# A change to a kernel

A Trainium2 kernel in raw Bass. Each change is traced through the code before it is run; then its result is given, and at the end why.

## The inputs

From the reference program:

~~~python
kernel_name = 'mk_macaron_d2_jaxref_r8_7d0402'
~~~

The reference program's inputs, by name, type and shape:

~~~text
L0_attn_x: float32 [8, 256, 128]
L0_attn_ln_scale: float32 [128]
L0_attn_ln_bias: float32 [128]
L0_attn_W_hidden: float32 [128, 512]
L0_attn_b_hidden: float32 [512]
L0_attn_W_qk: float32 [128, 128]
L0_attn_b_qk: float32 [128]
L0_attn_os_weight: float32 [2, 128]
L0_attn_os_bias: float32 [2, 128]
L0_attn_W_out: float32 [256, 128]
L0_attn_b_out: float32 [128]
L0_ffn_norm_scale: float32 [128]
L0_ffn_w_router: float32 [8, 128]
L0_ffn_w_up: float32 [8, 512, 128]
L0_ffn_w_down: float32 [8, 128, 256]
L1_attn_wq: float32 [128, 64]
L1_attn_bq: float32 [64]
L1_attn_wk: float32 [128, 64]
L1_attn_bk: float32 [64]
L1_attn_wv: float32 [128, 128]
L1_attn_bv: float32 [128]
L1_attn_wo: float32 [128, 128]
L1_attn_bo: float32 [128]
L1_ffn_norm_scale: float32 [128]
L1_ffn_w_router: float32 [8, 128]
L1_ffn_w_up: float32 [8, 704, 128]
L1_ffn_w_down: float32 [8, 128, 352]
~~~

## The kernel

This version passes the check below. Parts that the changes do not touch are left out, as marked.

~~~python
import concourse.bass as bass
from concourse import mybir
from contextlib import ExitStack
F32 = mybir.dt.float32
F32R = mybir.dt.float32r
BF16 = mybir.dt.bfloat16
I32 = mybir.dt.int32
ALU = mybir.AluOpType
ACT = mybir.ActivationFunctionType
AX = mybir.AxisListType
P = 128
NT = 512
TB = NT // P
NB = 4
E = 8
SEQ = 256
HID = 256
HIDDEN = (256, 352)
HCOLS = (256, 384)
HEADS, F, G = 16, 4, 8
LAYER = (0, 0, 1, 1)
BIAS = 2 * HID + 2 * P
HUGE = 3.0e38
GROUPS = [[0], [1], [2], [3]]
NG = len(GROUPS)
GROUP_OF = [g for b in range(NB) for g in range(NG) if b in GROUPS[g]]
TILES = [(2 * NT * len(g) + E * (P - 1)) // P for g in GROUPS]
CH = [TB * len(g) for g in GROUPS]
STEPS = sum(TILES)
START = [[s * STEPS + sum(TILES[:g]) for g in range(NG)] for s in range(4)]
SLOTS = 4 * STEPS
PHASE = [(s, g) for s in range(4) for g in range(NG) for _ in range(TILES[g])]
ROUNDS = [(s, g, a, min(4, TILES[g] - a)) for s in range(4) for g in range(NG) for a in range(0, TILES[g], 4)]
ROUND_AT = [START[s][g] + a - 2 for s, g, a, n in ROUNDS]
ROUND_OF = [r for r, (s, g, a, n) in enumerate(ROUNDS) for _ in range(n)]
LOAD_AT = [t - 2 for t in ROUND_AT]
STORE = 3
GATHER = 4
COMBINE = 9
T_AT = (9, None, 9, None)
R_AT = (21, 21, 25, None)
SCATTER = 11
LEAD = 41
SPAN = 60
FIRST_SLOT = -21
END_SLOT = SLOTS + 14
T_STAGES = ([(j,) for j in range(4, 16)],
            [(j,) for j in range(4, 16)] + [(16, 17), (18, 19), (20,), (21,)])
def end_of(s, b):
    g = GROUP_OF[b]
    return START[0][g] - LEAD if s < 0 else START[s][g] + TILES[g]
def chains(t):
    return [(s, b, t - end_of(s, b)) for s in range(-1, 4) for b in range(NB) if 0 <= t - end_of(s, b) < SPAN]
def t_stages(s, o):
    stages = T_STAGES[s // 2]
    return stages[o - T_AT[s]] if 0 <= o - T_AT[s] < len(stages) else ()
def route_at(s):
    return R_AT[0] if s < 0 else R_AT[s]
S2_TURN = {}
for t_ in range(FIRST_SLOT, END_SLOT):
    for r_ in range(len(ROUNDS)):
        if ROUND_AT[r_] == t_:
            S2_TURN["rows", r_] = len(S2_TURN) + 1
    for s_, b_, o_ in chains(t_):
        if s_ < 3:
            for name_, at_ in (("z", 5), ("score", 6), ("rank", 9)):
                if o_ == route_at(s_) + at_ and (name_ != "rank" or b_ == GROUPS[GROUP_OF[b_]][-1]):
                    S2_TURN[name_, s_ + 1, b_] = len(S2_TURN) + 1
UP_TURN = []
for n_, (s_, g_) in enumerate(PHASE):
    UP_TURN += [(n_, "both")] if LAYER[s_] == 0 else [(n_, "gate"), (n_, "up")]
UP_BANK = {turn: q for q, turn in enumerate(UP_TURN)}
class Links:
    def __init__(self, eng, sem):
        self.eng, self.sem, self.n = eng, sem, 0
    def __call__(self, ins):
        self.n += 1
        ins.then_inc(self.sem, 1)
        self.eng.wait_ge(self.sem, self.n)
def after(eng, sem, count):
    if count > 0:
        eng.wait_ge(sem, count)
def macaron(nc, x, up0, down0, up1, down1a, down1b, router, norm, att0_w, att0_qk, att0_out, att0_cols,
            att1_w, att1_out, bias_rows, out):
    ctx = ExitStack()
    with ctx:
        def sb(name, cols, dt=F32, rows=P):
            return ctx.enter_context(nc.sbuf_tensor(name, [rows, cols], dt))
        def sem(name):
            return ctx.enter_context(nc.semaphore(name))
        def bank(name):
            return ctx.enter_context(nc.psum_tensor(name, [P, NT], F32))
        upH = [sb(f"up{l}_hi", E * 2 * HIDDEN[l], F32R) for l in range(2)]
        upL = [sb(f"up{l}_lo", E * 2 * HIDDEN[l], F32R) for l in range(2)]
        dn0 = sb("down0", E * 2 * P)
        dn1a = sb("down1_a", E * 2 * P)
        dn1b = sb("down1_b", E * P)
        stage = sb("weight_stage", 2 * NT)
        X = sb("x_res", NB * NT)
        Z = sb("rms_out", NB * NT)
        xg = [sb(f"rows{i}", NT) for i in range(4)]
        xgH = [sb(f"rows_hi{i}", NT, F32R) for i in range(2)]
        xgL = [sb(f"rows_lo{i}", NT, F32R) for i in range(2)]
        hid = [sb(f"hidden{i}", 3 * P) for i in range(3)]
        hT = [sb(f"hidden_T{i}", 3 * P) for i in range(2)]
        ysb = [sb(f"y_tile{i}", P) for i in range(8)]
        gath = [sb(f"y_rows{i}", 2 * NT) for i in range(2)]
        region = sb("attention", 8 * NT)
        R = [region[:, i * NT:(i + 1) * NT] for i in range(8)]
        xT = sb("attn_xT", NT)
        spare = sb("spare", 2)
        a_st = sb("a_stats", TB * 6)
        a_mv = sb("a_meanvar", TB * 2)
        a_ve = sb("a_var", TB)
        a_rs = sb("a_rstd", TB)
        kden = sb("k_den", TB * 64)
        den = sb("den", TB * HEADS)
        rden = sb("rden", TB * HEADS)
        zT = sb("z_T", NT)
        b_st = sb("b_stats", TB * 6)
        b_mv = sb("b_meanvar", TB * 2)
        b_ve = sb("b_var", 2 * TB)
        b_rs = sb("b_rstd", 2 * TB)
        b_mul = sb("b_skip_mul", TB)
        b_add = sb("b_skip_add", TB)
        sc = sb("scores", TB * E)
        m1 = sb("top1", TB)
        m2 = sb("top2", TB)
        pm = sb("pick", TB)
        e1 = sb("is_max", TB * E)
        rest = sb("rest", TB * E)
        lg = sb("logits", TB * (E + 1))
        th = sb("tanh", TB * (E + 1))
        thn = sb("one_minus", TB * (E + 1))
        wsum = sb("w_sum", TB)
        w1 = [sb(f"w_first{b}", TB) for b in range(NB)]
        w2 = [sb(f"w_second{b}", TB) for b in range(NB)]
        pick = [sb(f"picked{g}", CH[g] * 2 * E) for g in range(NG)]
        chosen = [sb(f"chosen{g}", (CH[g] + 1) * E, BF16) for g in range(NG)]
        JT = max(CH)
        over_tile = sb("over_tile", E * JT)
        n_tiles = sb("n_tiles", E)
        end_tile = sb("end_tile", E)
        base = sb("base", E)
        row_of = sb("row_of", max(CH) * E)
        row_pick = sb("row_pick", max(CH) * 2 * E)
        pos_f = sb("rows_of_f", 2 * max(CH))
        pos = [sb(f"rows_of{g}", CH[g] * 2, I32) for g in range(NG)]
        is_end = sb("is_end", max(TILES) * E)
        eid_f = sb("expert_f", max(TILES))
        eid = [sb(f"expert{g}", TILES[g], I32) for g in range(NG)]
        ident = sb("ident", P)
        ones = sb("ones", P)
        tri = sb("tri", P)
        before_me = sb("before_me", P)
        before_b = sb("before_b", P, BF16)
        ones_b = sb("ones_b", P, BF16)
        mhalf = sb("minus_half", 2 * TB)
        row1 = sb("minus_row1", 1, rows=2)
        onesR = sb("ones_r", P, F32R, rows=2)
        prio = sb("priority", TB * E)
        tile_no = sb("tile_no", max(TILES) * E)
        tile_rows = sb("tile_rows", E * JT)
        zeros = sb("zeros", NT)
        brows = sb("bias_rows", BIAS, F32R, rows=2)
        bias_v, bias_o0, bias_qkv, bias_o1 = (brows[:, a:z] for a, z in ((0, HID), (HID, HID + P), (HID + P, 2 * HID + P), (2 * HID + P, BIAS)))
        wr = sb("router", 2 * E)
        wn = sb("norm", 2)
        w_hid = sb("a0_hidden", 2 * HID)
        w_qk = sb("a0_qk", P)
        w_o0 = sb("a0_out", 2 * P)
        cols0 = sb("a0_cols", 9)
        w_qkv = sb("a1_qkv", 2 * P)
        w_o1 = sb("a1_out", P)
        U = [bank(f"up_gate{i}") for i in range(3)]
        HY = [bank(f"hid_y{i}") for i in range(2)]
        S = [bank(f"side{i}") for i in range(3)]
        xg_d = [nc.dram_tensor(f"rows_dram{g}", [TILES[g] * P, P], F32, kind="Internal").ap() for g in range(NG)]
        y_d = [nc.dram_tensor(f"y_dram{g}", [TILES[g] * P, P], F32, kind="Internal").ap() for g in range(NG)]
        x_loaded = [sem(f"x_loaded{b}") for b in range(NB)]
        norm_loaded = sem("norm_loaded")
        small_loaded = sem("small_loaded")
        up0_loaded = [sem(f"up0_loaded{i}") for i in range(8)]
        stage_loaded = [sem(f"stage_loaded{i}") for i in range(2)]
        bias_loaded = sem("bias_loaded")
        down_loaded = sem("down_loaded")
        down1_loaded = sem("down1_loaded")
        zero_stored = [sem(f"zero_stored{g}") for g in range(NG)]
        scattered = [sem(f"scattered{g}") for g in range(NG)]
        rows_loaded = [sem(f"rows_loaded{i}") for i in range(4)]
        y_stored = [sem(f"y_stored{i}") for i in range(8)]
        gathered = [sem(f"gathered{b}") for b in range(NB)]
        out_stored = sem("out_stored")
        zeros_ready = sem("zeros_ready")
        consts, const_base, const_pe = sem("consts"), sem("const_base"), sem("const_pe")
        split_hi, split_lo = sem("split_hi"), sem("split_lo")
        bias_hi, bias_split = sem("bias_hi"), sem("bias_split")
        rows_T, rows_hi, s2_free = sem("rows_T"), sem("rows_hi"), sem("s2_free")
        gate_done, up_done = sem("gate_done"), sem("up_done")
        silu_done, mult_done = sem("silu_done"), sem("mult_done")
        hT_done, hT_copied = sem("hT_done"), sem("hT_copied")
        down_done, y_done = sem("down_done"), sem("y_done")
        x_done, combined = sem("x_done"), sem("combined")
        ln1_var, ln1_rstd = sem("ln1_var"), sem("ln1_rstd")
        yn_ready, ynT_ready, xT_ready = sem("yn_ready"), sem("ynT_ready"), sem("xT_ready")
        proj_ready, proj_used = sem("proj_ready"), sem("proj_used")
        qk_ready, sim_ready, relu_ready, sq_ready = sem("qk_ready"), sem("sim_ready"), sem("relu_ready"), sem("sq_ready")
        av_ready, og_ready, ao_ready = sem("av_ready"), sem("og_ready"), sem("ao_ready")
        qkv_ready, min_ready, v_ready, exp_ready = sem("qkv_ready"), sem("min_ready"), sem("v_ready"), sem("exp_ready")
        phi_ready, kv_ready, kcum_ready, den_used = sem("phi_ready"), sem("kv_ready"), sem("kcum_ready"), sem("den_used")
        cum_ready, cum_used = sem("cum_ready"), sem("cum_used")
        att_ready, attT_ready, attT_used = sem("att_ready"), sem("attT_ready"), sem("attT_used")
        b_var, b_rstd, z_ready, skip_done = sem("b_var"), sem("b_rstd"), sem("z_ready"), sem("skip_done")
        zT_ready, score_ready, d_ready, th_ready = sem("zT_ready"), sem("score_ready"), sem("d_ready"), sem("th_ready")
        chosen_ready, rank_ready, pos_ready, eid_ready = sem("chosen_ready"), sem("rank_ready"), sem("pos_ready"), sem("eid_ready")
        dve_link = sem("dve_link")
        def xs(t, b, at=0, n=NT):
            return t[:, b * NT + at:b * NT + at + n]
        def tiles(ap, cols=P):
            return ap.rearrange("p (t c) -> p t c", c=cols)
        def over(ap, n):
            return ap.unsqueeze(2).to_broadcast([ap.shape[0], ap.shape[1], n])
        def last_of(b):
            return b == GROUPS[GROUP_OF[b]][-1]
        def gidx(s, g):
            return NG * s + g + 1
        up0_pieces = [(up0[:, i * NT:(i + 1) * NT], upH[0][:, i * NT:(i + 1) * NT], upL[0][:, i * NT:(i + 1) * NT]) for i in range(8)]
        up1_pieces = [(up1[:, i * NT:(i + 1) * NT], upH[1][:, i * NT:(i + 1) * NT], upL[1][:, i * NT:(i + 1) * NT]) for i in range(11)]
        def piece_at(t):
            n, rem = divmod(t - 8, 4)
            return n if rem == 0 and 0 <= n < len(up1_pieces) else None
        HI_AT = {-20: (0, 1), -17: (2, 3), -14: (4, 5), -12: (6, 7)}
        LO_AT = {-17: (0, 1), -16: (2, 3), -9: (4, 5), -8: (6, 7)}
        block = ctx.enter_context(nc.Block())
        @block.sync
        def _(sp):
            def load_x(b):
                sp.dma_start(tiles(xs(X, b)), x[b * NT:(b + 1) * NT, :].rearrange("(t p) d -> p t d", p=P)).then_inc(x_loaded[b], 16)
            def load_stage(n):
                after(sp, split_lo, 8 + n - 1)
                sp.dma_start(stage[:, n % 2 * NT:(n % 2 + 1) * NT], up1_pieces[n][0]).then_inc(stage_loaded[n % 2], 16)
            def store_zeros(g):
                view = xg_d[g].rearrange("(p t) d -> p t d", p=P)
                for a in range(0, TILES[g], 4):
                    n = min(4, TILES[g] - a)
                    sp.dma_start(view[:, a:a + n, :], tiles(zeros[:, 0:n * P])).then_inc(zero_stored[g], 16)
            load_x(0)
            sp.dma_start(wn[:, :], norm).then_inc(norm_loaded, 16)
            sp.dma_start(wr[:, :], router).then_inc(norm_loaded, 16)
            for i in range(8):
                sp.dma_start(R[i], up0_pieces[i][0]).then_inc(up0_loaded[i], 16)
                if i == 3:
                    sp.wait_ge(zeros_ready, 1)
                    store_zeros(0)
            load_x(1)
            sp.dma_start(dn0[:, :], down0).then_inc(down_loaded, 16)
            load_x(2)
            load_x(3)
            sp.dma_start(stage[0:2, 0:BIAS], bias_rows).then_inc(bias_loaded, 16)
            for dst, src in ((w_hid, att0_w), (w_qk, att0_qk), (w_o0, att0_out), (cols0, att0_cols), (w_qkv, att1_w), (w_o1, att1_out)):
                sp.dma_start(dst[:, :], src).then_inc(small_loaded, 16)
            for g in range(1, NG):
                store_zeros(g)
            def load_rows(r):
                s, g, a, n = ROUNDS[r]
                sp.wait_ge(scattered[g], 16 * 2 * CH[g] * (s + 1))
                if r >= 4:
                    sp.wait_ge(s2_free, S2_TURN["rows", r - 4])
                sp.dma_start(tiles(xg[r % 4][:, 0:n * P]), xg_d[g][a * P:(a + n) * P, :].rearrange("(t p) d -> p t d", p=P)).then_inc(rows_loaded[r % 4], 16)
            def slot(t):
                n = t - STORE
                if 0 <= n < SLOTS:
                    s, g = PHASE[n]
                    a = n - START[s][g]
                    sp.wait_ge(y_done, n + 1)
                    sp.dma_start(y_d[g][a * P:(a + 1) * P, :], ysb[n % 8][:, :]).then_inc(y_stored[n % 8], 16)
                for r in range(len(ROUNDS)):
                    if LOAD_AT[r] == t:
                        load_rows(r)
                if piece_at(t + 4) is not None:
                    if piece_at(t + 4) == 0:
                        sp.wait_ge(bias_split, 1)
                    load_stage(piece_at(t + 4))
                if t == 52:
                    sp.dma_start(dn1a[:, :], down1a).then_inc(down1_loaded, 16)
                    sp.wait_ge(consts, 1)
                    sp.dma_start(dn1b[0:96, :], down1b).then_inc(down1_loaded, 16)
                for s, b, o in chains(t):
                    if s == 3 and o == COMBINE:
                        sp.wait_ge(x_done, NB * 3 + b + 1)
                        sp.dma_start(out[b * NT:(b + 1) * NT, :].rearrange("(t p) d -> p t d", p=P), tiles(xs(X, b))).then_inc(out_stored, 16)
            for t in range(FIRST_SLOT, END_SLOT):
                slot(t)
            sp.wait_ge(out_stored, 16 * NB)
        @block.gpsimd
        def _(pool):
            pool.memset(zeros[:, :], 0.0).then_inc(zeros_ready, 1)
            pool.memset(dn1b[:, :], 0.0)
            for i in range(3):
                last = pool.memset(hid[i][:, 2 * P:3 * P], 0.0)
            last.then_inc(consts, 1)
            pool.memset(ident[:, :], 0.0).then_inc(const_base, 1)
            pool.memset(tri[:, :], 1.0).then_inc(const_base, 1)
            pool.memset(before_me[:, :], 1.0).then_inc(const_base, 1)
            pool.memset(row1[:, :], -1.0).then_inc(const_base, 1)
            pool.memset(ones[:, :], 1.0)
            pool.memset(ones_b[:, :], 1.0)
            pool.memset(mhalf[:, :], -0.5)
            for e in range(E):
                pool.memset(tiles(prio[:, :], E)[:, :, e:e + 1], float(E - e))
            for j in range(max(TILES)):
                pool.memset(tile_no[:, j * E:(j + 1) * E], float(j))
            for j in range(JT):
                pool.memset(tiles(tile_rows[:, :], JT)[:, :, j:j + 1], float(j * P))
            for g in range(NG):
                last = pool.memset(chosen[g][:, CH[g] * E:(CH[g] + 1) * E], 0.0)
            last.then_inc(consts, 1)
            pool.wait_ge(const_base, 4)
            pool.affine_select(out=ident[:, :], in_=ident[:, :], compare_op=ALU.not_equal, fill=1.0, base=0,
                               pattern=[[-1, P]], channel_multiplier=1).then_inc(consts, 1)
            pool.affine_select(out=row1[:, :], in_=row1[:, :], compare_op=ALU.is_gt, fill=0.0, base=0,
                               pattern=[[0, 1]], channel_multiplier=1).then_inc(consts, 1)
            pool.affine_select(out=tri[:, :], in_=tri[:, :], compare_op=ALU.is_ge, fill=0.0, base=0,
                               pattern=[[1, P]], channel_multiplier=-1).then_inc(consts, 1)
            pool.affine_select(out=before_me[:, :], in_=before_me[:, :], compare_op=ALU.is_gt, fill=0.0, base=0,
                               pattern=[[1, P]], channel_multiplier=-1).then_inc(consts, 1)
            pool.wait_ge(consts, 6)
            pool.tensor_copy(before_b[:, :], before_me[:, :]).then_inc(const_pe, 1)
            def route(s1, b, o):
                k = NB * s1 + b + 1
                g = GROUP_OF[b]
                if o == 2:
                    pool.wait_ge(b_var, k)
                    pool.tensor_tensor(b_rs[:, :], b_ve[:, :], mhalf[:, :], ALU.pow).then_inc(b_rstd, 1)
                c = o - SCATTER
                if last_of(b) and 0 <= c < CH[g]:
                    if c == 0:
                        pool.wait_ge(pos_ready, gidx(s1, g))
                        if s1 == 0:
                            pool.wait_ge(zero_stored[g], 16 * ((TILES[g] + 3) // 4))
                    for at in (2 * c, 2 * c + 1):
                        pool.indirect_dma_start(out=xg_d[g], out_offset=bass.IndirectOffsetOnAxis(ap=pos[g][:, at:at + 1], axis=0),
                                                in_=xs(Z, GROUPS[g][c // TB], c % TB * P, P), in_offset=None,
                                                bounds_check=TILES[g] * P - 1, oob_is_err=False).then_inc(scattered[g], 16)
            def gather(s, b, o):
                g = GROUP_OF[b]
                c = o - GATHER
                if 0 <= c < TB:
                    if c == 0:
                        end = START[s][g] + TILES[g]
                        for n in range(end - 8, end):
                            pool.wait_ge(y_stored[n % 8], 16 * (n // 8 + 1))
                        after(pool, combined, NB * s + b - 1)
                    i = TB * GROUPS[g].index(b) + c
                    for k2 in range(2):
                        at = 2 * i + k2
                        pool.indirect_dma_start(out=gath[b % 2][:, (TB * k2 + c) * P:(TB * k2 + c + 1) * P], out_offset=None,
                                                in_=y_d[g], in_offset=bass.IndirectOffsetOnAxis(ap=pos[g][:, at:at + 1], axis=0),
                                                bounds_check=TILES[g] * P - 1, oob_is_err=False).then_inc(gathered[b], 16)
            def attention(l, j, ka):
                if j == 5:
                    pool.wait_ge(ln1_var, ka + 4 * l)
                    pool.tensor_tensor(a_rs[:, :], a_ve[:, :], mhalf[:, 0:TB], ALU.pow).then_inc(ln1_rstd, 1)
                if l == 1 and j in (13, 14, 15, 16):
                    t = j - 13
                    if t == 0:
                        pool.wait_ge(phi_ready, ka)
                    if t % 2 == 0:
                        pool.wait_ge(v_ready, 2 * ka - 1 + t // 2)
                    kk = R[0][:, t * P + 64:(t + 1) * P].rearrange("p (h f) -> p h f", f=F)
                    vv = R[1][:, t * P:(t + 1) * P].rearrange("p (h g) -> p h g", g=G)
                    pool.tensor_tensor(R[3 + t].rearrange("p (h f g) -> p h f g", f=F, g=G),
                                       kk.unsqueeze(3).to_broadcast([P, HEADS, F, G]),
                                       vv.unsqueeze(2).to_broadcast([P, HEADS, F, G]), ALU.mult).then_inc(kv_ready, 1)
            def slot(t):
                for s, b, o in chains(t):
                    if s in (0, 2):
                        for j in t_stages(s, o):
                            attention(s // 2, j, b + 1)
                    if s < 3:
                        route(s + 1, b, o - route_at(s))
                    if s >= 0:
                        gather(s, b, o)
            for t in range(FIRST_SLOT, END_SLOT):
                slot(t)
        @block.scalar
        def _(act):
            def store_zeros(g):
                per = TILES[g] * P // P
                view = xg_d[g].rearrange("(p t) d -> p t d", p=P)
                for a in range(0, per, 4):
                    n = min(4, per - a)
                    last = act.dma_start(view[:, a:a + n, :], tiles(zeros[:, 0:n * P])).then_inc(zero_stored[g], 16)
            def copy_hid(n):
                l = LAYER[PHASE[n][0]]
                act.wait_ge(hT_done, n + 1)
                after(act, down_done, n - 1)
                act.activation(hT[n % 2][:, 0:HCOLS[l]], HY[n % 2][:, 0:HCOLS[l]], ACT.Copy).then_inc(hT_copied, 1)
            def store_y(n):
                act.wait_ge(down_done, n + 1)
                if n >= 8:
                    act.wait_ge(y_stored[n % 8], 16 * (n // 8))
                act.activation(ysb[n % 8][:, :], HY[n % 2][:, 3 * P:4 * P], ACT.Copy).then_inc(y_done, 1)
            def silu(n):
                l = LAYER[PHASE[n][0]]
                act.wait_ge(gate_done, n + 1)
                after(act, hT_done, n - 2)
                w = HIDDEN[l]
                if l == 0:
                    src = U[UP_BANK[n, "both"] % 3][:, w:2 * w]
                else:
                    src = U[UP_BANK[n, "gate"] % 3][:, 0:w]
                act.activation(hid[n % 3][:, 0:w], src, ACT.Silu).then_inc(silu_done, 1)
            def rows(r):
                s, g, a, n = ROUNDS[r]
                act.wait_ge(rows_T, r + 1)
                if r >= 2:
                    before = START[ROUNDS[r - 2][0]][ROUNDS[r - 2][1]] + ROUNDS[r - 2][2] + ROUNDS[r - 2][3]
                    tile_up_done(before)
                act.activation(xgH[r % 2][:, 0:n * P], S[2][:, 0:n * P], ACT.Copy, scale=wn[:, LAYER[s]:LAYER[s] + 1]).then_inc(rows_hi, 1)
            def tile_up_done(count):
                act.wait_ge(gate_done, count)
                after(act, up_done, count - 2 * STEPS)
            def route(s1, b, o):
                l = LAYER[s1]
                k = NB * s1 + b + 1
                if o == 5:
                    act.wait_ge(zT_ready, k)
                    act.activation(zT[:, :], S[2][:, :], ACT.Copy, scale=wn[:, l:l + 1]).then_inc(s2_free, 1)
                if o == 9:
                    act.wait_ge(d_ready, k)
                    if l == 0:
                        act.activation(th[:, 0:TB], lg[:, 0:TB], ACT.Tanh, scale=0.5).then_inc(th_ready, 1)
                    else:
                        act.activation(th[:, :], lg[:, :], ACT.Tanh, scale=0.5).then_inc(th_ready, 1)
            def attention(l, j, ka):
                if j == 7:
                    act.wait_ge(ynT_ready, ka + 4 * l)
                    if l == 0:
                        act.activation(xT[:, :], S[1][:, :], ACT.Identity, scale=cols0[:, 0:1], bias=cols0[:, 1:2]).then_inc(xT_ready, 1)
                    else:
                        act.activation(xT[:, :], S[1][:, :], ACT.Copy).then_inc(xT_ready, 1)
                if l == 0:
                    for i in {8: (0, 1), 9: (2, 3), 10: (4,)}.get(j, ()):
                        act.wait_ge(proj_ready, 5 * ka - 4 + i)
                        dst, src, bias = ((R[0], S[0], cols0[:, 2:3]), (R[2], S[1], cols0[:, 3:4]), (R[3], S[0], cols0[:, 4:5]),
                                          (R[4], S[1], 0.0), (R[5], S[0], 0.0))[i]
                        act.activation(dst, src[:, :], ACT.Silu, bias=bias).then_inc(proj_used, 1)
                    if j in (11, 12):
                        q = j - 11
                        act.wait_ge(sim_ready, 2 * ka - 1 + q)
                        act.activation(R[6 + q], S[1 - q][:, :], ACT.Relu, scale=1.0 / SEQ).then_inc(relu_ready, 1)
                else:
                    if j in (10, 13):
                        q = (j - 10) // 3
                        if q == 0:
                            act.wait_ge(min_ready, 2 * ka - 1)
                        else:
                            act.wait_ge(phi_ready, ka)
                        act.activation(tiles(R[1][:, q * SEQ:(q + 1) * SEQ]), tiles(S[q][:, :], 2 * P)[:, :, P:2 * P], ACT.Copy).then_inc(v_ready, 1)
                    if j == 11:
                        act.wait_ge(min_ready, 2 * ka)
                        act.activation(R[2], R[2], ACT.Exp).then_inc(exp_ready, 1)
                        act.activation(spare[:, 1:2], ones[:, 0:1], ACT.Silu)
                    if j == 20:
                        act.wait_ge(attT_ready, ka)
                        act.activation(R[1], S[1][:, :], ACT.Copy).then_inc(attT_used, 1)
            def split_hi_piece0(n):
                act.wait_ge(up0_loaded[n], 16)
                act.activation(up0_pieces[n][1], R[n], ACT.Copy).then_inc(split_hi, 1)
            def split_hi_piece1(n):
                act.wait_ge(stage_loaded[n % 2], 16 * (n // 2 + 1))
                act.activation(up1_pieces[n][1], stage[:, n % 2 * NT:(n % 2 + 1) * NT], ACT.Copy).then_inc(split_hi, 1)
            def slot(t):
                if 0 <= t - 2 < SLOTS:
                    copy_hid(t - 2)
                if 0 <= t - 3 < SLOTS:
                    store_y(t - 3)
                if 0 <= t < SLOTS:
                    silu(t)
                for r in range(len(ROUNDS)):
                    if ROUND_AT[r] == t:
                        rows(r)
                for s, b, o in chains(t):
                    if s in (0, 2):
                        for j in t_stages(s, o):
                            attention(s // 2, j, b + 1)
                    if s < 3:
                        route(s + 1, b, o - route_at(s))
                if t in HI_AT:
                    for n in HI_AT[t]:
                        split_hi_piece0(n)
                if piece_at(t) is not None:
                    split_hi_piece1(piece_at(t))
                if t == 1:
                    act.wait_ge(bias_loaded, 16)
                    act.activation(brows[:, :], stage[0:2, 0:BIAS], ACT.Copy).then_inc(bias_hi, 1)
            act.wait_ge(consts, 6)
            act.activation(spare[:, 0:1], ones[:, 0:1], ACT.Silu)
            act.activation(onesR[:, :], ones[0:2, :], ACT.Copy)
            act.wait_ge(norm_loaded, 32)
            for t in range(FIRST_SLOT, END_SLOT):
                slot(t)
        @block.vector
        def _(dve):
            link = Links(dve, dve_link)
            def mult(n):
                l = LAYER[PHASE[n][0]]
                w = HIDDEN[l]
                dve.wait_ge(silu_done, n + 1)
                if l == 0:
                    u = U[UP_BANK[n, "both"] % 3][:, 0:w]
                else:
                    dve.wait_ge(up_done, n + 1 - 2 * STEPS)
                    u = U[UP_BANK[n, "up"] % 3][:, 0:w]
                h = hid[n % 3][:, 0:w]
                dve.tensor_tensor(h, u, h, ALU.mult).then_inc(mult_done, 1)
            def rows(r):
                s, g, a, n = ROUNDS[r]
                l = LAYER[s]
                dve.wait_ge(rows_hi, r + 1)
                dve.scalar_tensor_tensor(xgL[r % 2][:, 0:n * P], S[2][:, 0:n * P], wn[:, l:l + 1], xgH[r % 2][:, 0:n * P].bitcast(F32),
                                         ALU.mult, ALU.subtract).then_inc(s2_free, 1)
            def stats(b, st, mv, ve, eps2, alone, done, part):
                if part == 0:
                    for t in range(TB):
                        last = dve.bn_stats(st[:, 6 * t:6 * t + 6], xs(X, b, t * P, P))
                    link(last)
                    return
                for t in range(TB):
                    last = dve.bn_aggr(mv[:, 2 * t:2 * t + 2], st[:, 6 * t:6 * t + 6])
                link(last)
                var = mv[:, 1:2 * TB:2]
                ins = dve.tensor_scalar(ve[:, 0:TB], var, 1e-5, None, ALU.add)
                if eps2 is not None:
                    link(ins)
                    both = ve[:, TB:2 * TB] if alone else ve[:, 0:TB]
                    ins = dve.scalar_tensor_tensor(both, ve[:, 0:TB], eps2, var, ALU.mult, ALU.add)
                ins.then_inc(done, 1)
            def normalise(dst, b, mv, rs):
                for c in range(TB):
                    last = dve.tensor_scalar(dst[:, c * P:(c + 1) * P], xs(X, b, c * P, P), mv[:, 2 * c:2 * c + 1], rs[:, c:c + 1],
                                             ALU.subtract, ALU.mult)
                return last
            def combine(s, b, o):
                if o != COMBINE:
                    return
                dve.wait_ge(gathered[b], 16 * 2 * TB * (s + 1))
                dve.wait_ge(skip_done, NB * s + b + 1)
                for k2, wk in ((0, w1[b]), (1, w2[b])):
                    for c in range(TB):
                        last = dve.scalar_tensor_tensor(xs(X, b, c * P, P), gath[b % 2][:, (TB * k2 + c) * P:(TB * k2 + c + 1) * P], wk[:, c:c + 1],
                                                        xs(X, b, c * P, P), ALU.mult, ALU.add)
                    if k2 == 0:
                        link(last)
                last.then_inc(combined, 1)
                dve.wait_ge(combined, NB * s + b + 1)
                if s in (1, 3):
                    dve.memset(spare[:, 0:1], 0.0).then_inc(x_done, 1)
            def route(s1, b, o):
                l = LAYER[s1]
                k = NB * s1 + b + 1
                g = GROUP_OF[b]
                c0 = TB * GROUPS[g].index(b)
                v = lambda t: tiles(t[:, :], E)
                picked = pick[g][:, :].rearrange("p (c k e) -> p c k e", k=2, e=E)
                oh1, oh2 = (picked[:, c0:c0 + TB, i, :] for i in range(2))
                if o == 0:
                    if s1 == 0:
                        dve.wait_ge(x_loaded[b], 16)
                    else:
                        dve.wait_ge(x_done, k - NB)
                    stats(b, b_st, b_mv, b_ve, 1e-6, True, b_var, 0)
                if o == 1:
                    stats(b, b_st, b_mv, b_ve, 1e-6, True, b_var, 1)
                mu = b_mv[:, 0:2 * TB:2]
                if o == 3:
                    dve.wait_ge(b_rstd, k)
                    normalise(xs(Z, b), b, b_mv, b_rs[:, TB:2 * TB]).then_inc(z_ready, 1)
                if o == 12:
                    dve.tensor_scalar(b_mul[:, :], b_rs[:, 0:TB], 0.5, 1.0, ALU.mult, ALU.add)
                    link(dve.scalar_tensor_tensor(b_add[:, :], mu, -0.5, b_rs[:, 0:TB], ALU.mult, ALU.mult))
                    for c in range(TB):
                        last = dve.tensor_scalar(xs(X, b, c * P, P), xs(X, b, c * P, P), b_mul[:, c:c + 1], b_add[:, c:c + 1], ALU.mult, ALU.add)
                    last.then_inc(skip_done, 1)
                if o == 6:
                    dve.wait_ge(score_ready, k)
                    dve.tensor_copy(sc[:, :], S[2][:, 0:TB * E]).then_inc(s2_free, 1)
                    dve.wait_ge(s2_free, S2_TURN["score", s1, b])
                    link(dve.tensor_reduce(m1[:, :], v(sc), AX.X, ALU.max))
                    link(dve.tensor_tensor(v(e1), v(sc), over(m1[:, :], E), ALU.is_equal))
                    link(dve.tensor_tensor(e1[:, :], e1[:, :], prio[:, :], ALU.mult))
                    link(dve.tensor_reduce(pm[:, :], v(e1), AX.X, ALU.max))
                if o == 7:
                    link(dve.tensor_tensor(oh1, v(e1), over(pm[:, :], E), ALU.is_equal))
                    link(dve.scalar_tensor_tensor(v(rest), oh1, -HUGE, v(sc), ALU.mult, ALU.add))
                    link(dve.tensor_reduce(m2[:, :], v(rest), AX.X, ALU.max))
                    link(dve.tensor_tensor(v(e1), v(rest), over(m2[:, :], E), ALU.is_equal))
                    link(dve.tensor_tensor(e1[:, :], e1[:, :], prio[:, :], ALU.mult))
                if o == 8:
                    link(dve.tensor_reduce(pm[:, :], v(e1), AX.X, ALU.max))
                    link(dve.tensor_tensor(oh2, v(e1), over(pm[:, :], E), ALU.is_equal))
                    dve.tensor_tensor(tiles(chosen[g][:, c0 * E:(c0 + TB) * E], E), oh1, oh2, ALU.add).then_inc(chosen_ready, 1)
                    if l == 0:
                        dve.tensor_tensor(lg[:, 0:TB], m1[:, :], m2[:, :], ALU.subtract).then_inc(d_ready, 1)
                    else:
                        dve.tensor_tensor(lg[:, TB * E:TB * (E + 1)], m2[:, :], m1[:, :], ALU.subtract)
                        dve.tensor_tensor(tiles(lg[:, 0:TB * E], E), v(sc), over(m1[:, :], E), ALU.subtract).then_inc(d_ready, 1)
                if o == 11:
                    weights(l, b, k)
            def assign(s1, b, o):
                g = GROUP_OF[b]
                picked = pick[g][:, :].rearrange("p (c k e) -> p c k e", k=2, e=E)
                if o == 10 and last_of(b):
                    n = CH[g]
                    t = TILES[g]
                    dve.wait_ge(rank_ready, gidx(s1, g))
                    total = S[2][:, n * E:(n + 1) * E]
                    many = tiles(over_tile[:, :], JT)
# ... lines 620 to 625 left out
                    dve.scalar_tensor_tensor(ro, first_row, float(P), tiles(S[2][:, 0:n * E], E), ALU.mult, ALU.add).then_inc(s2_free, 1)
                    dve.wait_ge(s2_free, S2_TURN["rank", s1, b])
                    both = row_pick[:, 0:n * 2 * E].rearrange("p (c k e) -> p c k e", k=2, e=E)
                    link(dve.tensor_tensor(both, picked, ro.unsqueeze(2).to_broadcast([P, n, 2, E]), ALU.mult))
# ... lines 630 to 633 left out
                    link(dve.tensor_reduce(eid_f[0:1, 0:t], ended, AX.X, ALU.add))
                    dve.tensor_scalar(eid[g][0:1, :], eid_f[0:1, 0:t], float(E - 1), None, ALU.min).then_inc(eid_ready, 1)
            def weights(l, b, k):
                dve.wait_ge(th_ready, k)
# ... lines 638 to 640 left out
                else:
# ... lines 642 to 645 left out
                    link(dve.reciprocal(wsum[:, :], wsum[:, :]))
                    link(dve.tensor_scalar(w1[b][:, :], wsum[:, :], 0.5, None, ALU.mult))
                    link(dve.tensor_tensor(w2[b][:, :], w1[b][:, :], lg[:, TB * E:TB * (E + 1)], ALU.mult))
            def attention(l, s, j, b, ka):
                if j in (4, 5):
                    stats(b, a_st, a_mv, a_ve, 1e-5 if l == 0 else None, False, ln1_var, j - 4)
                if j == 6:
                    dve.wait_ge(ln1_rstd, ka + 4 * l)
                    normalise(R[0], b, a_mv, a_rs).then_inc(yn_ready, 1)
                if l == 0:
                    if j == 9:
                        dve.wait_ge(proj_used, 5 * ka - 4)
                        link(dve.tensor_scalar(R[1], R[0], cols0[:, 5:6], cols0[:, 7:8], ALU.mult, ALU.add))
                        dve.tensor_scalar(R[0], R[0], cols0[:, 6:7], cols0[:, 8:9], ALU.mult, ALU.add).then_inc(qk_ready, 1)
                    if j in (11, 12):
                        q = j - 11
                        dve.wait_ge(relu_ready, 2 * ka - 1 + q)
                        dve.tensor_tensor(R[6 + q], R[6 + q], R[6 + q], ALU.mult).then_inc(sq_ready, 1)
                    if j in (13, 14):
                        q = j - 13
                        dve.wait_ge(av_ready, 2 * ka - 1 + q)
                        gate = tiles(region[:, 2 * NT:4 * NT], NT)[:, :, q * SEQ:(q + 1) * SEQ]
                        dve.tensor_tensor(gate, tiles(S[1 - q][:, :], SEQ), gate, ALU.mult).then_inc(og_ready, 1)
                    if j == 15:
                        dve.wait_ge(ao_ready, ka)
                        dve.tensor_tensor(xs(X, b), xs(X, b), S[1][:, :], ALU.add).then_inc(x_done, 1)
                else:
                    if j in (9, 10):
                        q = j - 9
                        dve.wait_ge(qkv_ready, 2 * ka - 1 + q)
                        dve.tensor_scalar(tiles(R[2][:, q * SEQ:(q + 1) * SEQ]), tiles(S[q][:, :], 2 * P)[:, :, 0:P], 0.0, None,
                                          ALU.min).then_inc(min_ready, 1)
                    if j == 12:
                        dve.wait_ge(exp_ready, ka)
                        for q in range(2):
                            last = dve.scalar_tensor_tensor(tiles(R[0][:, q * SEQ:(q + 1) * SEQ]), tiles(S[q][:, :], 2 * P)[:, :, 0:P],
                                                            0.0, tiles(R[2][:, q * SEQ:(q + 1) * SEQ]), ALU.max, ALU.add)
                        last.then_inc(phi_ready, 1)
                    if j == 15:
                        dve.wait_ge(kcum_ready, ka)
                        dve.tensor_tensor(tiles(kden[:, :], 64), tiles(S[0][:, 0:TB * 64], 64), tiles(R[0])[:, :, 0:64], ALU.mult).then_inc(den_used, 1)
                        dve.wait_ge(den_used, ka)
                        link(dve.tensor_reduce(den[:, :], kden[:, :].rearrange("p (a f) -> p a f", f=F), AX.X, ALU.add))
                        link(dve.tensor_scalar(den[:, :], den[:, :], 1e-6, None, ALU.add))
                        link(dve.reciprocal(rden[:, :], den[:, :]))
                    if j in (16, 17, 18, 19):
                        t = j - 16
                        dve.wait_ge(cum_ready, 4 * ka - 3 + t)
                        qq = R[0][:, t * P:t * P + 64].rearrange("p (h f) -> p h f", f=F)
                        dve.tensor_tensor(R[2].rearrange("p (h f g) -> p h f g", f=F, g=G),
                                          S[(t + 1) % 2][:, :].rearrange("p (h f g) -> p h f g", f=F, g=G),
                                          qq.unsqueeze(3).to_broadcast([P, HEADS, F, G]), ALU.mult).then_inc(cum_used, 1)
                        dve.wait_ge(cum_used, 4 * ka - 3 + t)
                        link(dve.tensor_reduce(xT[:, t * P:(t + 1) * P].rearrange("p (h g) -> p h g", g=G),
                                               R[2].rearrange("p (h f g) -> p h g f", f=F, g=G), AX.X, ALU.add))
                    if j == 19:
                        o = xT[:, :].rearrange("p (a g) -> p a g", g=G)
                        dve.tensor_tensor(o, o, over(rden[:, :], G), ALU.mult).then_inc(att_ready, 1)
                    if j == 21:
                        dve.wait_ge(ao_ready, NB + ka)
                        dve.tensor_tensor(xs(X, b), xs(X, b), S[0][:, :], ALU.add).then_inc(x_done, 1)
            def slot(t):
                if 0 <= t < SLOTS:
                    mult(t)
                for s, b, o in chains(t):
                    if s < 3:
                        assign(s + 1, b, o - route_at(s))
                for r in range(len(ROUNDS)):
                    if ROUND_AT[r] == t:
                        rows(r)
                for s, b, o in chains(t):
                    if s >= 0:
                        combine(s, b, o)
                    if s in (0, 2):
                        for j in t_stages(s, o):
                            attention(s // 2, s, j, b, b + 1)
                    if s < 3:
                        route(s + 1, b, o - route_at(s))
                n = piece_at(t)
                if n is not None:
                    dve.wait_ge(split_hi, 8 + n + 1)
                    dve.tensor_tensor(up1_pieces[n][2], stage[:, n % 2 * NT:(n % 2 + 1) * NT], up1_pieces[n][1].bitcast(F32), ALU.subtract).then_inc(split_lo, 1)
                for n in LO_AT.get(t, ()):
                    _, hi, lo = up0_pieces[n]
                    dve.wait_ge(split_hi, n + 1)
                    dve.tensor_tensor(lo, R[n], hi.bitcast(F32), ALU.subtract).then_inc(split_lo, 1)
                if t == 1:
                    dve.wait_ge(bias_hi, 1)
                    dve.scalar_tensor_tensor(brows[:, :], brows[:, :].bitcast(F32), row1[:, 0:1], stage[0:2, 0:BIAS],
                                             ALU.mult, ALU.add).then_inc(bias_split, 1)
# ... lines 736 to 740 left out
        def _(pe):
            def claim(kind, *key):
                after(pe, s2_free, S2_TURN[(kind, *key)] - 1)
            def transpose_hid(n):
                pe.wait_ge(mult_done, n + 1)
                after(pe, y_done, n - 1)
                for c in range(HCOLS[LAYER[PHASE[n][0]]] // P):
                    last = pe.transpose(HY[n % 2][:, c * P:(c + 1) * P], hid[n % 3][:, c * P:(c + 1) * P], ident[:, :])
                last.then_inc(hT_done, 1)
            held = {}
            def down(n):
                l = LAYER[PHASE[n][0]]
                v = held.pop(n)
                pe.wait_ge(hT_copied, n + 1)
                y = HY[n % 2][:, 3 * P:4 * P]
                for c in range(2):
                    w = (dn0, dn1a)[l][:, bass.ds(v * (2 * P) + c * P, P)]
                    last = pe.matmul(y, hT[n % 2][:, c * P:(c + 1) * P], w, start=(c == 0), stop=(l == 0 and c == 1))
                if l == 1:
                    last = pe.matmul(y, hT[n % 2][:, 2 * P:3 * P], dn1b[:, bass.ds(v * P, P)], start=False, stop=True)
                last.then_inc(down_done, 1)
            def bank_free(q):
                if q < 3:
                    return
                n, kind = UP_TURN[q - 3]
                if kind == "gate":
                    pe.wait_ge(silu_done, n + 1)
                else:
                    pe.wait_ge(mult_done, n + 1)
            def up(n):
# ... lines 771 to 788 left out
                if l == 0:
# ... lines 790 to 793 left out
                    pe.matmul(U[q % 3][:, :], th_, wl, start=False, stop=False)
                    pe.matmul(U[q % 3][:, :], tl, wh, start=False, stop=True).then_inc(gate_done, 1)
                else:
                    for kind, at, done in (("gate", w, gate_done), ("up", 0, up_done)):
                        q = UP_BANK[n, kind]
                        bank_free(q)
# ... lines 800 to 804 left out
            def rows(r):
                s, g, a, n = ROUNDS[r]
                pe.wait_ge(rows_loaded[r % 4], 16 * (r // 4 + 1))
                claim("rows", r)
                for c in range(n):
                    last = pe.transpose(S[2][:, c * P:(c + 1) * P], xg[r % 4][:, c * P:(c + 1) * P], ident[:, :])
                last.then_inc(rows_T, 1)
            def route(s1, b, o):
                l = LAYER[s1]
                k = NB * s1 + b + 1
                g = GROUP_OF[b]
                if o == 5:
                    pe.wait_ge(z_ready, k)
                    claim("z", s1, b)
                    for t in range(TB):
                        last = pe.transpose(S[2][:, t * P:(t + 1) * P], xs(Z, b, t * P, P), ident[:, :])
                    last.then_inc(zT_ready, 1)
                if o == 6:
                    claim("score", s1, b)
                    for t in range(TB):
                        last = pe.matmul(S[2][:, t * E:(t + 1) * E], zT[:, t * P:(t + 1) * P], wr[:, l * E:(l + 1) * E], start=True, stop=True)
                    last.then_inc(score_ready, 1)
                if o == 9 and last_of(b):
                    n = CH[g]
                    pe.wait_ge(chosen_ready, k)
                    claim("rank", s1, b)
                    pe.matmul(S[2][:, 0:(n + 1) * E], before_b[:, :], chosen[g][:, :], start=True, stop=False)
                    for c in range(n):
                        col = chosen[g][:, c * E:(c + 1) * E].unsqueeze(1).to_broadcast([P, n - c, E])
                        last = pe.matmul(tiles(S[2][:, (c + 1) * E:(n + 1) * E], E), ones_b[:, :], col, start=False, stop=(c == n - 1))
                    last.then_inc(rank_ready, 1)
# ... lines 836 to 928 left out
            def slot(t):
                if 0 <= t - 2 < SLOTS:
                    transpose_hid(t - 2)
                if 0 <= t - 3 < SLOTS:
                    down(t - 3)
                if 0 <= t < SLOTS:
                    up(t)
                for r in range(len(ROUNDS)):
                    if ROUND_AT[r] == t:
                        rows(r)
                for s, b, o in chains(t):
                    if s in (0, 2):
                        for j in t_stages(s, o):
                            attention(s // 2, j, b + 1)
                    if s < 3:
                        route(s + 1, b, o - route_at(s))
            pe.wait_ge(consts, 6)
            pe.wait_ge(const_pe, 1)
# ... lines 947 to 949 left out
_OUTS = [((8, 256, 128), "float32")]
def kernel(**inputs):
# ... lines 952 to 955 left out
    def up(w):
        e, h2, d = w.shape
        return w.transpose(2, 0, 1).reshape(d, e * h2)
    def down(w, first, rows, chunks):
        part = w[:, :, first:first + rows * chunks]
        e, d, _ = part.shape
        return part.transpose(2, 0, 1).reshape(chunks, rows, e, d).transpose(1, 2, 0, 3).reshape(rows, -1)
    def cols(*vectors):
        return np.stack(vectors, axis=1)
# ... lines 965 to 986 left out
    for name, a in arrays.items():
        a = np.ascontiguousarray(a)
        feed[f"in_{name}"] = a
        args.append(nc.dram_tensor(f"in_{name}", a.shape, mybir.dt.from_np(a.dtype), kind="ExternalInput").ap())
    args.append(nc.dram_tensor("out", [2048, P], F32, kind="ExternalOutput").ap())
# ... lines 992 to 995 left out
~~~

## The check

Each version is built for the chip and then run in the instruction-level simulator with its race detector on. The run must end, and the outputs must be finite and agree with the reference within bounds. A version can fail by a data race, a semaphore race, a deadlock, NaN or inf, wrong values, a read of memory that it has not written, or a refusal by the build. The simulator fills memory that was never written with NaN and refuses most reads of bytes that still belong to an earlier tile. The race detector takes semaphore waits and drains, with what follows from them, as order. Queue order serves between TensorE's matmuls and transposes, except in the row-tile case below; on another engine it does not order a compute instruction's write after an earlier compute instruction's read, whatever the distance. It also counts as data races, when nothing orders them, two engines on one PSUM bank and 32-partition quadrant, reads included; two matmuls from different row tiles of one tiling mode into one bank and quadrant; and two Pool instructions in which different Q7 cores both read or both write the same 16 partitions, the cores being counted from each operand's start partition. A wait on an engine's compute instruction covers its earlier compute instructions. Most reads of SBUF or PSUM bytes last written under another tensor's name are refused, padding included.

## Change 1, to the kernel above

~~~diff
--- before.py
+++ after.py
@@ -36,11 +36,11 @@
 LOAD_AT = [t - 2 for t in ROUND_AT]
 STORE = 3
 GATHER = 4
-COMBINE = 9
-T_AT = (9, None, 9, None)
-R_AT = (21, 21, 25, None)
+COMBINE = 8
+T_AT = (8, None, 9, None)
+R_AT = (19, 19, 27, None)
 SCATTER = 11
-LEAD = 41
+LEAD = 39
 SPAN = 60
 FIRST_SLOT = -21
 END_SLOT = SLOTS + 14
@@ -326,7 +326,9 @@
                                pattern=[[1, P]], channel_multiplier=-1).then_inc(consts, 1)
             pool.wait_ge(consts, 6)
             pool.tensor_copy(before_b[:, :], before_me[:, :]).then_inc(const_pe, 1)
-            def route(s1, b, o):
+            def keep_pace(t):
+                after(pool, gate_done, min(t, SLOTS))
+            def route(s1, b, o, t):
                 k = NB * s1 + b + 1
                 g = GROUP_OF[b]
                 if o == 2:
@@ -336,16 +338,20 @@
                 if last_of(b) and 0 <= c < CH[g]:
                     if c == 0:
                         pool.wait_ge(pos_ready, gidx(s1, g))
+                    if s1 > 0:
+                        keep_pace(t)
+                    if c == 0:
                         if s1 == 0:
                             pool.wait_ge(zero_stored[g], 16 * ((TILES[g] + 3) // 4))
                     for at in (2 * c, 2 * c + 1):
                         pool.indirect_dma_start(out=xg_d[g], out_offset=bass.IndirectOffsetOnAxis(ap=pos[g][:, at:at + 1], axis=0),
                                                 in_=xs(Z, GROUPS[g][c // TB], c % TB * P, P), in_offset=None,
                                                 bounds_check=TILES[g] * P - 1, oob_is_err=False).then_inc(scattered[g], 16)
-            def gather(s, b, o):
+            def gather(s, b, o, t):
                 g = GROUP_OF[b]
                 c = o - GATHER
                 if 0 <= c < TB:
+                    keep_pace(t)
                     if c == 0:
                         end = START[s][g] + TILES[g]
                         for n in range(end - 8, end):
@@ -378,9 +384,9 @@
                         for j in t_stages(s, o):
                             attention(s // 2, j, b + 1)
                     if s < 3:
-                        route(s + 1, b, o - route_at(s))
+                        route(s + 1, b, o - route_at(s), t)
                     if s >= 0:
-                        gather(s, b, o)
+                        gather(s, b, o, t)
             for t in range(FIRST_SLOT, END_SLOT):
                 slot(t)
         @block.scalar
~~~

### Trace

**Step 1. The diff, hunk by hunk.**
- Constants: `COMBINE` 9→8, `T_AT[0]` 9→8, `R_AT` (21,21,25)→(19,19,27), `LEAD` 41→39. These move DVE, PE, ACT and Pool work among slots. They touch the shared `b_*` and `a_*` scratch, `S[0..2]`, the `S2_TURN` order, `gath` and `X`.
- New Pool helper `keep_pace(t)`: a wait on `gate_done` for `min(t, SLOTS)`.
- `route` on Pool gets `t`. For `s1 > 0` each scatter slot first waits through `keep_pace`.
- `gather` on Pool gets `t` and waits through `keep_pace` in each of its four slots.
- The two calls in Pool's `slot` pass `t`.

**Step 2. Numbers.**
- `TILES[g] = (1024 + 1016)//128 = 15`, `STEPS = 60`, `SLOTS = 240`, `CH = 4`, and `START[s][g] = 60s + 15g`.
- `end_of(-1,b) = 15b − 39`. For `s >= 0` it is `60s + 15b + 15`.
- Slot in which the route of a chain has `o = 0`:
  - `s = -1`: 15b−39+19 = 15b−20. Before it was 15b−41+21, the same.
  - `s = 0`: 34+15b (was 36+15b).
  - `s = 1`: 94+15b (was 96+15b).
  - `s = 2`: 162+15b (was 160+15b).

**Step 3. Can `keep_pace` stop the machine?**
Pool at slot t waits for `gate_done >= t`, that is, for PE's `up(t-1)`. Do tiles up to t−1 need a scatter that Pool issues at slot t or later?
- `s = 0`, b = 0: scatters fall in slots 45..48, and the first load for `START[1][0] = 60` is at slot 56.
- `s = 1`: scatters at 105..108, load at 116.
- `s = 2`: scatters at 173..176, load at 176 and `ROUND_AT` 178. The scatter in slot 176 waits for `up(175)`, a tile of `s = 2, g = 3` (165..179), whose rows were scattered long before.
- The gathers at the tail are clamped to 240.

PE's slots up to t−1 thus need only earlier Pool slots, and this suspicion closes. The count is a plain increasing wait on PE's increments.

**Step 4. `S2_TURN` with the new offsets.**
Rows rounds fall at slots 13, 2, 6 and 10 mod 15.
- For `s = 0, 1` the z, score and rank turns fall at 9, 10 and 13, so score and rank now share slots with a rows round.
- For `s = 2` they fall at 2, 3 and 6, so z and rank do.

Does PE claim in table order? The table lists rows first in a slot, then chains. PE's `slot` calls `rows(r)` and then `route`, which agrees.

Slot ≡ 10: z was released by ACT in slot 9. PE transposes rows, ACT runs `rows`, DVE releases in `rows`, then PE's score claim passes, and DVE's copy comes later in its slot. Slot ≡ 2: ACT does `rows` before its z copy, and DVE's `rows` waits only for that. Slots ≡ 13 and 6: DVE's `assign` runs one slot later. Route windows of different chains (30–35 for `s = -1, b = 3`; 39–44 for `s = 0, b = 0`) do not overlap. Closed.

**Step 5. Attention and route in the same slot.**
For `s = 0`, stage `j = 15` is at o = 8+11 = 19, and the next route starts at o = 19. DVE's loop calls `attention` before `route`. The route waits `dve.wait_ge(x_done, k - NB)`, that is b+1, the value this attention gives. For `s = 2` the stages run 9..24 and the route starts at 27. Combine at 8 waits for `gathered[b]` of all eight gathers, the last pair issued at o = 7. Closed.

**Step 6. The `b_*` scratch where the first two chains meet.**
`b_st`, `b_mv`, `b_ve` and `b_rs` exist once, for all chains. Is a route finished with them before the next one writes?
- Within one `s` the stride is 15 slots. The last read is at o = 12, and the next chain's o = 1 comes 16 slots after this chain's o = 0.
- From `s = 0, b = 3` (base 79, o = 12 at 91) to `s = 1, b = 0` (base 94) there is room, and likewise from 139 to 162.
- From `s = -1, b = 3` (base 25, o = 12 at slot 37) to `s = 0, b = 0` (base 34): o = 0 at 34, o = 1 at 35, o = 2 at 36, o = 3 at 37.

Before the change the second base was 36, so its o = 1 fell in slot 37. Chains are listed with `s = -1` first, so the o = 12 block preceded that write. The margin was exactly zero slots, and the change takes two.

**Step 7. Following that overlap.**
- DVE slot 35, `route(1, 0, o=1)`: `stats(... b_mv, b_ve ...)` overwrites `b_mv` with block 0's mean and variance, and increments `b_var` to k = 5.
- Pool slot 36, `route(1, 0, o=2)`: `pool.wait_ge(b_var, k)` with 5, then `pool.tensor_tensor(b_rs[:, :], b_ve[:, :], ...)` writes all of `b_rs`.
- DVE slot 37, chain `s = -1, b = 3`, o = 12: `dve.tensor_scalar(b_mul[:, :], b_rs[:, 0:TB], ...)` and the `b_add` instruction read `b_rs` and `mu`.

Does a wait put Pool's write before or after that read? The wait on `b_rstd` for 5 stands in `route(1, 0, o=3)`, later in DVE's slot 37. Pool's write waits only for DVE's slot 35, which precedes the read.

**Step 8. Could another wait order it indirectly?**
- DVE in slots 36 and 37 waits for `silu_done`, for `th_ready` 4 in `weights` (partly left out), and for `split_hi` of piece 7.
- These lead to ACT, PE and SP. SP's loads through slot 37 wait for `scattered[2]`, filled by Pool in slots 21..24; `scattered[3]` is first awaited in slot 41.
- Gather for `s = 0, b = 1` occupies Pool slots 34..37. DVE awaits it at combine, slot 38, after the read.
- The new `keep_pace` waits make Pool wait for PE; they never make DVE wait for Pool.
- Pool's scatter c = 0 in slot 36 waits `pos_ready` 4, given by DVE in slot 35, again before the read.

No edge connects the two accesses in either direction. The Trainium skill's architecture page says the engines run in parallel, synchronise only through semaphores, and that unsynced access to the same memory is a hazard. The suspicion stands: a Pool write and a DVE read of `b_rs` are unordered.

**Step 9. The values too.**
`mu` at slot 37 is already block 0's, since DVE's `link` has completed that write. Block 3's skip `b_add` is therefore wrong on any schedule, giving finite wrong numbers at the end. The other route scratch, `sc`, `lg` and `th`, is next written at slot 40 or later, past its last reads at slot 36.

**Step 10. Forecast.**
The unordered pair on `b_rs` around slots 36 and 37 exists on every schedule and is met early in the run, well before outputs are compared. Wrong values from `b_mv` and `b_rs` rank second. The `keep_pace` waits and `S2_TURN` close. A data race is expected.

Verdict before the run: it fails with a data race (chance of passing: 4 in 100).

### Result

The version failed with a data race.

~~~text
RaceCondition: Single-core race (core 0)
READ(b_rstd) without proper synchronization with prior op WRITE(b_rstd) which is Pool instruction #97, but this READ is only synchronized with Pool instructions through #90.
Prior Instruction I-1003 :  PL TensorTensor wait:S[b_var]>=5 out=[dt.float32@b_rstd_set:[[8, 128], [1, 8]]] in=[dt.float32@b_var_set:[[8, 128], [1, 8]], dt.float32@minus_half_set:[[8, 128], [1, 8]]] op=AluOpType.pow  update:S[b_rstd]++1
Current Instruction I-5050 : DVE TensorScalarPtr out=[dt.float32@b_skip_mul_set:[[4, 128], [1, 4]]] in=[dt.float32@b_rstd_set:[[8, 128], [1, 4]], 0.5, 1] op0=AluOpType.mult reverse0=False op1=AluOpType.add reverse1=False apply_transpose=False is_tensor_scalar_addr=False is_scalar_tensor_tensor=False is_tensor_tensor_scan=False negate_second_output=False 
~~~

## Trying a fix

Step 7 names the message's pair: Pool #97, I-1003, writes `b_rs` after `b_var` 5, while I-5050 reads it into `b_mul`. Both `b_rs` and `mu` need their last read before slot 35. Reading at `o == 9` supplies that and keeps the new offsets.

~~~diff
--- before.py
+++ after.py
@@ -584,5 +584,5 @@
                     dve.wait_ge(b_rstd, k)
                     normalise(xs(Z, b), b, b_mv, b_rs[:, TB:2 * TB]).then_inc(z_ready, 1)
-                if o == 12:
+                if o == 9:
                     dve.tensor_scalar(b_mul[:, :], b_rs[:, 0:TB], 0.5, 1.0, ALU.mult, ALU.add)
                     link(dve.scalar_tensor_tensor(b_add[:, :], mu, -0.5, b_rs[:, 0:TB], ALU.mult, ALU.mult))
~~~

Block 3's skip now falls in slot 34. The link on `b_add` completes its reads of `b_rs` and `mu` before slot 35 overwrites `b_mv` and gives `b_var` 5, so Pool's write follows them. `X` is still read by `normalise` earlier, and that same link orders the update. `combine` keeps its `skip_done` wait. The remaining risk is a second fault in the shifted attention or `S2_TURN` order, partly in left-out lines. Chance of passing: 87 in 100.

The patched version passed the check.

The run confirms that taking the skip at `o == 9` removes the race and leaves the outputs within bounds; it was not run on a chip. This cures the fault and keeps every line of the change, giving up only the skip's later place in DVE's queue. "need their last read before slot 35" is too strict: `o == 10` would read in slot 35, still ahead of the next chain's `o == 1` block.

## Why change 1 failed

Single-copy scratch is safe only if its last read is ordered before the next write. Here the increment of `b_var` to 5, which admits Pool's write of `b_rs`, came two slots before the read. Formerly the read and that increment shared slot 37, and `chains` listing `s = -1` first protected them. A chip is harmed too: the Trainium skill's architecture page says engines run in parallel and synchronise only through semaphores, and block 3 would use block 0's mean regardless (not run).

The trace in hindsight. Step 8's list of DVE waits is short by one: a rows round (`s = 0, g = 2, a = 8`) falls in slot 36, so DVE's `rows` also waits for `rows_hi` there. That wait leads back through ACT and PE to SP's load in slot 34, behind `scattered[2]`, which step 8 covers. Step 6 decided the case, by setting o = 12 at slot 37 against o = 1 at slot 35, and step 7 named the pair. The message bears out step 8's conclusion that no indirect wait ordered Pool's write before the read. Step 8 touches the partly omitted `weights`, but its `th_ready` wait is printed. Step 9's second fault, block 0's mean in `mu`, follows from DVE order, but the check stopped at the race before it could show. The patched version lacks it: `b_add` is computed in slot 34, ahead of the new `bn_aggr` in slot 35.

To carry over. When a change retimes a slot-scheduled pipeline, recompute the gap between the last use of single-copy scratch in one pass and its first rewrite in the next, especially where offsets cancel and a lead constant alone sets the gap.
